# A change to a kernel

A Trainium2 kernel in raw Bass. Each change is traced through the code before it is run; then its result is given, and at the end why.

## The inputs

From the reference program:

~~~python
kernel_name = 'mk_gnn_preln_d4_gnn_r16_098c9e'
~~~

The reference program's inputs, by name, type and shape:

~~~text
x: float32 [3125, 256]
src: int32 [103125]
dst: int32 [103125]
edge_weight: float32 [103125]
L0_gnn_W1: float32 [256, 256]
L0_gnn_W2: float32 [256, 256]
L0_gnn_b: float32 [256]
L1_gnn_W: float32 [256, 256]
L1_gnn_b: float32 [256]
L1_gnn_W1: float32 [256, 256]
L1_gnn_b1: float32 [256]
L1_gnn_W2: float32 [256, 256]
L1_gnn_b2: float32 [256]
L2_gnn_W0: float32 [256, 256]
L2_gnn_b0: float32 [256]
L2_gnn_W1: float32 [256, 256]
L2_gnn_b1: float32 [256]
L2_gnn_gamma: float32 [256]
L2_gnn_beta: float32 [256]
L3_gnn_W: float32 [256, 256]
L3_gnn_attn_l: float32 [4, 64]
L3_gnn_attn_r: float32 [4, 64]
~~~

## The kernel

This version passes the check below. Parts that the changes do not touch are left out, as marked.

~~~python
import concourse.bass as bass
from concourse import mybir
import math
from contextlib import ExitStack
F32 = mybir.dt.float32
I32 = mybir.dt.int32
BF16 = mybir.dt.bfloat16
F32R = mybir.dt.float32r
ALU = mybir.AluOpType
ACT = mybir.ActivationFunctionType
AX = mybir.AxisListType
P = 128
N = 3125
D = 256
NT = -(-N // P)
NP = NT * P
E = 103125
EC = -(-E // P)
EP = EC * P
SH = 64
WS = 3 * SH
SB = 8
G = 26
NG = EC // G
GS = 8
# ... lines 26 to 34 stand in the diff
LONG = 8
CELLS = NP * NP
TAIL = 24
KF = EP + EC
MANY = 256
LN_EPS = 1e-5
H = 4
HD = D // H
FW = HD + 1
def skewed(eng, n, main, late=None, begun=False):
    late = late or (lambda k, s, r: None)
    if not begun:
        main(0, 0, 0)
    with eng.Fori(0, (n - 1) // 2) as i:
        main(2 * i + 1, 1, i)
        late(2 * i, 0, i)
        main(2 * i + 2, 0, i + 1)
        late(2 * i + 1, 1, i)
    if n % 2 == 0:
        main(n - 1, 1, n // 2 - 1)
        late(n - 2, 0, n // 2 - 1)
        late(n - 1, 1, n // 2 - 1)
    else:
        late(n - 1, 0, n // 2)
# ... lines 59 to 72 left out
class Chain:
    def __init__(self, eng, sem):
        self.eng, self.sem, self.n, self.rounds = eng, sem, 0, 0
    def do(self, ins):
        self.n += 1
        ins.then_inc(self.sem, 1)
    def after(self):
        self.eng.wait_ge(self.sem, self.rounds + self.n)
    def run(self, n, per, tile):
        start = self.n
        def counted(k, s, r):
            self.n, self.rounds = start, k * per
            tile(k, s, r)
            assert self.n - start == per, self.n - start
        skewed(self.eng, n, counted)
# ... lines 88 to 94 stand in the diff
        if name not in sems:
            sems[name] = ctx.enter_context(nc.semaphore(name))
        return sems[name]
# ... lines 98 to 104 stand in the diff
        counts_t = nc.dram_tensor("counts_t", [NT, P, NT, P], BF16)
        x1 = nc.dram_tensor("x_kept", [P, NT, D], F32)
        psum = ctx.enter_context(nc.psum_tensor("psum", [P, 8, 512], F32))
        xs = sb("xs", [P, NT, D])
        hx = sb("hx", [P, NT, D + 1])
        ident = sb("ident", [P, P])
# ... lines 111 to 117 left out
        shared = Shared()
        shared.most = sb("most", [P, 1])
# ... lines 120 to 123 left out
            ch.after()
        def aggregate_stats(ch):
            for t in range(NT):
                ch.do(ch.eng.bn_aggr(mv[:, t, :], stats[:, t, :]))
# ... lines 128 to 133 stand in the diff
        shared.counts, shared.counts_b, shared.counts_t, shared.x1 = counts, counts_b, counts_t, x1
        shared.psum, shared.xs = psum, xs
        shared.hx, shared.ident, shared.rso = hx, ident, rso
        shared.dinv, shared.rstd, shared.shift = dinv, rstd, shift
        shared.stats = stats
        shared.mv, shared.eps, shared.layernorm_stats = mv, eps, layernorm_stats
        shared.aggregate_stats, shared.sems = aggregate_stats, sems
        big = sb("big", [P, NT * H * FW])
        small = sb("small", [P, 4 * D])
        shared.big, shared.small = big, small
        shared.acc = big[:, 0:2 * NP].rearrange("p (o s) -> p o s", o=2)
        shared.wz = small[:, 0:2 * D].rearrange("p (c o) -> p c o", c=2)
        shared.wo = small[:, 2 * D:4 * D].rearrange("p (c o) -> p c o", c=2)
        shared.bz = sb("bz", [P, 2])
        phase_edges_and_l0(nc, sem, sb, shared)
        phase_l123(nc, sem, sb, shared, out)
def phase_edges_and_l0(nc, sem, sb, a):
    psum, xs, hx, ident, rso, dinv = a.psum, a.xs, a.hx, a.ident, a.rso, a.dinv
    rstd, shift, mv, eps = a.rstd, a.shift, a.mv, a.eps
    table, keyflat = a.table.ap(), a.keyflat.ap()
# ... lines 154 to 156 left out
    with ctx:
        def buf(name, shape, dt=F32):
            return sb(name, shape, dt, ctx)
        def pieces(flat, *shapes):
            at, got = 0, []
            for dt, *shape in shapes:
                n = -(-math.prod(shape) * (2 if dt == BF16 else 4) // 4)
                assert at + n <= flat.shape[-1], (at, n, flat.shape)
                t = flat[:, at:at + n]
                t = t if dt == F32 else t.bitcast(dt)
                names = "abcd"[:len(shape)]
                got.append(t.rearrange(f"p ({' '.join(names)}) -> p {' '.join(names)}", **dict(zip(names, shape))))
                at += n
            return got
        tk = buf("tk", [P, 2, NT, P, 2])
        zero = tk[:, 1, :, :, :].rearrange("p j d c -> p (j d c)")
# ... lines 173 to 176 left out
        wt = region[:, 2, :].rearrange("p (j s) -> p j s", j=NT)
        srci, ahead, key, fl, sent, red = pieces(
            region[:, :, :].rearrange("p a n -> p (a n)"), (I32, EC), (I32, 4 * EC),
# ... lines 180 to 190 stand in the diff
        ewt = buf("ewt", [P, EC])
        col = buf("l1col", [P, 10])
        bc = buf("bc", [P, 2, D])
        idxT = buf("idxT", [P, EC], I32)
        valT = buf("valT", [P, EC, 2])
        io = buf("io", [P, P])
        identb = buf("identb", [P, P], BF16)
        zbb = buf("zbb", [P, 512], BF16)
        st = buf("st", [P, 6])
        sti = buf("sti", [1, 1], I32)
        gmm = buf("gmm", [GR * NGS, 2])
        ends, endi = buf("ends", [1, 2, NGS]), buf("endi", [1, 2, NGS], I32)
# ... lines 203 to 215 left out
        away, flat = e1[:, :].rearrange("p (s e) -> p s e", s=2), sq[:, 0:P]
# ... lines 217 to 222 left out
        ranks = g1[0:1, 0:NGS]
        st1, mv1 = buf("st1", [P, 6]), buf("mv1", [P, 2])
        ln1 = buf("ln1", [P, 4])
# ... lines 226 to 239 stand in the diff
        block = ctx.enter_context(nc.Block())
# ... lines 241 to 255 stand in the diff
            eng.dma_start(wl1, a.w1[0:2 * D, :].rearrange("(c p) o -> p c o", p=P)).then_inc(sem("ld3"), 16)
            eng.dma_start(wo[:, :, :], a.w1[2 * D:3 * D, :].rearrange("(c p) o -> p c o", p=P)).then_inc(sem("ld3"), 16)
# ... lines 258 to 270 stand in the diff
            def load(k, s, r):
                eng.wait_ge(sem("tv"), 7 * k + 7)
                eng.sem_inc(sem("pass"), 1)
                eng.wait_ge(sem("ct"), k + 1)
                eng.sem_inc(sem("pass"), 1)
                eng.wait_ge(sem("wt"), k + 1)
                eng.sem_inc(sem("pass"), 1)
# ... lines 278 to 283 left out
                eng.sem_inc(sem("pass"), 1)
# ... lines 285 to 297 left out
        def _(eng):
            made = [0]
            def do(ins):
# ... lines 301 to 324 stand in the diff
                    eng.wait_ge(sem("cleared"), tiles)
                    eng.sem_inc(sem("pass"), 1)
# ... lines 327 to 333 stand in the diff
                        rests += 1
                    eng.indirect_dma_start(out=table, out_offset=bass.IndirectOffsetOnAxis(idxT[:, c:c + 1], 0),
                                           in_=valT[:, c, :], in_offset=None).then_inc(sem(f"scat{n % 2}"), 16)
                    if n and c == min(EC - 1, GS * g + (6 if n < NGS - 3 else 2)):
                        finish(n - 1)
            finish(NGS - 1)
        @block.vector
# ... lines 341 to 350 stand in the diff
            after()
            do(eng.tensor_reduce(st[:, 0:3], fl, AX.X, ALU.max))
            after()
            do(eng.tensor_tensor(st[:, 3:4], st[:, 0:1], st[:, 2:3], ALU.max))
            do(eng.tensor_scalar(st[:, 4:5], st[:, 1:2], float(LONG), None, ALU.mult))
            after()
            do(eng.scalar_tensor_tensor(out=st[:, 5:6], in0=st[:, 3:4], scalar=float(EP // SH + 1), in1=st[:, 4:5],
# ... lines 358 to 386 stand in the diff
                do(eng.tensor_copy(ends[:, :, :], endi[:, :, :]))
# ... lines 388 to 395 stand in the diff
                def equal(m, b):
                    out = eq[:, m % 2, :, :].rearrange("p f (j e) -> p f j e", j=SB)
                    eng.wait_ge(sem("we"), 8 * (c * blocks + b) + m + 1)
                    eng.wait_ge(sem("ef"), 8 * (c * blocks + b) + m + 1)
                    eng.tensor_tensor(out, kbp[:, s, :].unsqueeze(1).unsqueeze(1).to_broadcast([P, 2, SB, P]),
                                      overlap(win[:, s, :, SB * m:SB * m + P]), ALU.is_equal).then_inc(sem("eq"), 1)
                def weigh(m, b):
                    eng.wait_ge(sem("eq"), 8 * (c * blocks + b) + m + 1)
                    eng.wait_ge(sem("wf"), 8 * (c * blocks + b) + m + 1)
                    eng.tensor_tensor(many(wF[:, m % 2, :]), many(eq[:, m % 2, 0, :]),
                                      overlap(ewp[:, s, SB * m:SB * m + P]), ALU.mult).then_inc(sem("we"), 1)
                eng.wait_ge(sem(f"base{s}"), 32 * (c // 2) + 32)
                with eng.Fori(0, blocks) as b:
                    eng.wait_ge(sem(f"inp{s}"), (c // 2) * blocks + b + 1)
                    equal(0, b)
                    for m in range(1, SH // SB):
                        equal(m, b)
                        weigh(m - 1, b)
# ... lines 414 to 422 stand in the diff
                    do(eng.tensor_reduce(red[:, i, :], p.rearrange("p (j e) -> p e j", j=512 // P), AX.X, ALU.add))
                after()
                do(eng.scalar_tensor_tensor(out=red[:, 0, :], in0=red[:, 0, :], scalar=1.0, in1=away[:, s, :], op0=ALU.min, op1=ALU.mult))
                do(eng.tensor_tensor(red[:, 2, :], red[:, 2, :], ewb[:, s, :], ALU.add))
                after()
# ... lines 428 to 445 stand in the diff
            do(eng.tensor_copy(lob, t1))
            do(eng.tensor_copy(hib, t0))
            after()
            tile_k = io[0:1, 0:NT].unsqueeze(2).to_broadcast([1, NT, NGS])
# ... lines 450 to 473 left out
            eng.wait_ge(sem("io2"), 1)
            def onehot(g, s, r):
                cols = lambda t: t[:, bass.ds(G * g, G)].unsqueeze(1)
                if not (isinstance(g, int) and g == 0):
                    eng.wait_ge(sem("hfree"), g)
                eng.tensor_tensor(hlo[:, s, :, :], cols(lob).to_broadcast([P, P, G]), io2, ALU.is_equal).then_inc(sem("hot"), 1)
# ... lines 480 to 511 left out
            after()
            eng.sem_inc(sem("scaled"), 1)
            eng.wait_ge(sem("fold"), 1)
            do(eng.tensor_copy(wz[:, :, :].rearrange("p c o -> p (c o)"), pwz))
# ... lines 516 to 522 stand in the diff
            after()
            eng.sem_inc(sem("ab"), 2)
            eng.sem_inc(sem("af"), 3)
            ch2 = Chain(eng, sem("dve2"))
            begun = ch.n
            def step(cur, prev, last=False):
# ... lines 529 to 537 left out
                def itself(w):
                    eng.tensor_tensor(w, w, ident[:, :], ALU.add).then_inc(sem("diag"), 1)
# ... lines 540 to 574 left out
                if cur:
# ... lines 576 to 591 left out
                    eng.sem_inc(sem("pass"), 1)
                    do(eng.bn_stats(st1[:, :], row(xs, at)))
                    after()
                    eng.sem_inc(sem("pass"), 1)
# ... lines 596 to 609 left out
                    assert ch.n == begun + 13, ch.n - begun
                if last:
                    own()
            overlapped(eng, step)
# ... lines 614 to 620 stand in the diff
                eng.dma_start(d.rearrange("(p c) -> p c", p=w), sent[0:w, :]).then_inc(sem("flat"), 16)
            eng.wait_ge(sem("key"), 1)
            eng.dma_start(kf(keyflat[KF:KF + EP]), key).then_inc(sem("flat"), 16)
# ... lines 624 to 636 stand in the diff
                    eng.wait_ge(sem(f"free{s}"), (c // 2) * blocks + b + 1)
                    for to, t, off in ((win[:, s, 0, :], keyflat, SH * b + (KF + e + 1)),
                                       (win[:, s, 1, :], keyflat, (KF + e - SH) - SH * b),
                                       (ewin[:, s, :], a.ew, SH * b + (e + 1))):
                        eng.dma_start(to[:, 0:P + SH - 1], window(t, off)).then_inc(sem(f"win{s}"), 16)
                    eng.wait_ge(sem(f"base{s}"), 32 * (c // 2) + 32)
# ... lines 643 to 651 stand in the diff
            eng.activation(shift[:, :], mv[:, :, 1], ACT.Sqrt, bias=eps[:, :]).then_inc(sem("stat_r"), 1)
            eng.wait_ge(sem("stat_r"), 2)
            eng.activation(od2[:, 0, :], od2[:, 1, :], ACT.Sqrt).then_inc(sem("stat_r"), 1)
            eng.sem_inc(sem("ct"), 2)
            eng.sem_inc(sem("wt"), 2)
            eng.wait_ge(sem("scaled"), 1)
            for t in range(NT):
# ... lines 659 to 665 stand in the diff
                w = min(4, NT - 4 * g)
                eng.wait_ge(sem("tc"), 7 * k + g + 1)
                if g == 0 and not (isinstance(k, int) and k == 0):
# ... lines 669 to 671 left out
            def normal(k, to):
# ... lines 673 to 677 left out
                eng.sem_inc(sem("pass"), 1)
                eng.activation(to[:, :], xs[:, bass.ds(tile_at(k), 1), :].rearrange("p a d -> p (a d)"), ACT.Relu,
                               bias=ln1[:, 3:4], scale=ln1[:, 2:3]).then_inc(sem("g1"), 1)
            def step(cur, prev, last=False):
# ... lines 682 to 696 left out
                eng.sem_inc(sem("pass"), 1)
                eng.dma_start(counts[bass.ds(at, 1), :, :, :].rearrange("a p j d -> (a p) j d"), cs).then_inc(sem("cs_out"), 16)
# ... lines 699 to 705 left out
                eng.sem_inc(sem("pass"), 1)
                eng.dma_start(counts_t[:, :, bass.ds(at, 1), :].rearrange("j p k s -> p (j k) s"), ct).then_inc(sem("ct_out"), 16)
# ... lines 708 to 713 left out
                eng.sem_inc(sem("pass"), 1)
                eng.dma_start(counts_b[bass.ds(at, 1), :, :, :].rearrange("a p j d -> (a p) j d"), cb).then_inc(sem("cb_out"), 16)
# ... lines 716 to 723 left out
        @block.tensor
        def _(eng):
            mm = lambda o, l, r_, st, sp: eng.matmul(o, l, r_, start=st, stop=sp, skip_group_check=True)
# ... lines 727 to 733 stand in the diff
                def same(m, b):
                    eng.wait_ge(sem("eq"), 8 * (c * blocks + b) + m + 1)
                    for f, p in ((0, pF), (1, pB)):
                        for h in range(SB * P // 512):
                            last = mm(p, identb[:, :], eq[:, m % 2, f, 512 * h:512 * h + 512], False, False)
                    last.then_inc(sem("ef"), 1)
                def weights(m, b):
                    eng.wait_ge(sem("we"), 8 * (c * blocks + b) + m + 3)
                    for h in range(SB * P // 512):
                        last = mm(pW, ident[:, :], wF[:, m % 2, 512 * h:512 * h + 512], False, False)
                    last.then_inc(sem("wf"), 1)
                first = zeros(True, False)
                if c == 0:
                    first[1].then_inc(sem("ef"), 2)
                    first[2].then_inc(sem("wf"), 2)
                with eng.Fori(0, blocks) as b:
                    same(0, b)
                    for m in range(1, SH // SB):
                        same(m, b)
# ... lines 753 to 769 stand in the diff
                for c in range(G):
                    last = mm(ph, hlo[:, s, :, c], hhi[:, s, :, :, c].rearrange("p a n -> p (a n)"), False, False)
                last.then_inc(sem("hfree"), 1)
            skewed(eng, NG, degrees)
            mm(ph, identb[:, :], zbb[:, 0:4 * NT], False, True).then_inc(sem("deg"), 1)
            eng.wait_ge(sem("ld3"), 96)
            for m in range(2):
                for c in range(2):
                    mm(pwz[:, m * D:(m + 1) * D], wl1[:, c, m * P:(m + 1) * P], wl1[:, 2 + c, :], c == 0, c == 1)
            for m in range(2):
# ... lines 780 to 786 stand in the diff
                    o = (j - 4 * g) * P
                    last = eng.transpose(pC[:, g % 3, o:o + P], tk[:, s, j, :, 0], ident[:, :])
                last.then_inc(sem("tc"), 1)
# ... lines 790 to 844 left out
            eng.wait_ge(sem("cols"), QB)
# ... lines 846 to 849 left out
def phase_l12(nc, sem, sb, a, f):
    psum, xs, hx, ident = a.psum, a.xs, a.hx, a.ident
    flat2 = lambda t: t.rearrange("p a d -> p (a d)")
    with ExitStack() as ctx:
# ... lines 854 to 860 left out
        first = lambda g: min(4 * g, 3 * g + 4)
# ... lines 862 to 864 left out
        rows = lambda t: min(P, N - t * P)
# ... lines 866 to 890 left out
        w3, at, prod = buf("l3w", [P, 2, D + 2 * H]), buf("l3at", [P, 2, D]), buf("l3prod", [P, 2, D])
# ... lines 892 to 895 left out
        pT3, pF = psum[:, 4:6, 0:D], psum[:, 6:8, 0:D + 2 * H]
# ... lines 897 to 899 left out
        def _(eng):
            eng.dma_start(w[:, :, :], a.w2.rearrange("(c p) o -> p c o", p=P)).then_inc(s_("par"), 16)
            eng.dma_start(b1[:, :], a.vecs[3:4, :].to_broadcast([P, D])).then_inc(s_("par"), 16)
            eng.dma_start(col[:, :], a.cols).then_inc(s_("par"), 16)
            for n in range(NQ * JC):
# ... lines 905 to 912 left out
                if n == 2 * NB:
                    eng.wait_ge(m_("x"), (NT + 1) // 2)
                    eng.dma_start(a.x1.ap(), xs[:, :, :]).then_inc(s_("kept"), 16)
                if n == NB:
                    eng.dma_start(w3[:, :, 0:D], a.w3.rearrange("(c p) o -> p c o", p=P)).then_inc(s_("par3"), 16)
                    for i in range(2):
                        eng.dma_start(at[:, i, :], a.vecs[6 + i:7 + i, :].to_broadcast([P, D])).then_inc(s_("par3"), 16)
# ... lines 920 to 924 left out
        def _(eng):
            eng.wait_ge(s_("edge"), 1)
            eng.partition_all_reduce(f.edges[:, :], f.edge[:, :], P, bass.bass_isa.ReduceOp.max).then_inc(s_("edges"), 1)
        @block.scalar
        def _(eng):
# ... lines 930 to 935 left out
            def columns_of(n):
                for i, two in pairs_of(n):
                    eng.wait_ge(m_("T"), 2 * n + i + 1)
                    w = len(two) * P
                    eng.activation(acc[:, :, over(two)], pA[:, 0:2 * w].rearrange("p (c s) -> p c s", c=2), ACT.Copy).then_inc(m_("hT"), 1)
            def first_normal(n):
# ... lines 942 to 945 left out
                for t in tiles(n):
                    eng.activation(hx[:, t, 0:D], xs[:, t, :], ACT.Relu, bias=sh[:, t:t + 1], scale=rs[:, t:t + 1]).then_inc(m_("hx"), 1)
# ... lines 948 to 974 left out
            def feats(t):
                eng.wait_ge(s_("F"), t + 1)
                eng.activation(f.ftx[:, t, :, 0:HD], pF[:, t % 2, 0:D].rearrange("p (h d) -> p h d", h=H), ACT.Copy)
                eng.activation(f.sc[:, t, :], pF[:, t % 2, D:D + 2 * H], ACT.Copy).then_inc(s_("sc"), 1)
# ... lines 979 to 985 left out
            for g in range(NQ):
                eng.wait_ge(s_("ln"), g + 1)
                for i, t in enumerate(tiles(g)):
                    if t >= NH:
                        eng.wait_ge(s_("T3"), t - NH + 1)
                    eng.activation(h3[:, t % NH, :], xs[:, t, :], ACT.Relu, bias=sh[:, t:t + 1], scale=rs[:, t:t + 1]).then_inc(s_("h"), 1)
# ... lines 992 to 1002 left out
        def _(eng):
            mm = lambda o, l, r_, st, sp: eng.matmul(o, l, r_, start=st, stop=sp, skip_group_check=True)
# ... lines 1005 to 1061 left out
            for n in range(NQ * JC):
                g, j0 = n // JC, JC * (n % JC)
                cols = len(batch(g)) * P
# ... lines 1065 to 1283 left out
def l2_exact(nc, sem, sb, a, f):
    psum, xs, hx, ident = a.psum, a.xs, a.hx, a.ident
    flat2 = lambda t: t.rearrange("p a d -> p (a d)")
    with ExitStack() as ctx:
# ... lines 1288 to 1294 left out
        rows = lambda t: min(P, N - t * P)
# ... lines 1296 to 1306 left out
        w3, at, prod = buf("l3xw", [P, 2, D + 2 * H]), buf("l3xat", [P, 2, D]), buf("l3xprod", [P, 2, D])
# ... lines 1308 to 1312 left out
        pT3, pF = psum[:, 4:6, 0:D], psum[:, 6:8, 0:D + 2 * H]
# ... lines 1314 to 1380 left out
        def _(eng):
            mm = lambda o, l, r_, st, sp: eng.matmul(o, l, r_, start=st, stop=sp, skip_group_check=True)
# ... lines 1383 to 1402 left out
            for n in range(NQ * JC):
                g, j0 = n // JC, JC * (n % JC)
                cols = real(g)
# ... lines 1406 to 1578 left out
RANGES = [(0, 7), (7, 6), (13, 6), (19, 6), (19, 3), (22, 3)]
# ... lines 1580 to 1625 left out
    def sem(name):
        if name not in sems:
            sems[name] = ctx.enter_context(nc.semaphore(name))
        return sems[name]
    return sem
def cleared(nc, handles):
# ... lines 1632 to 1638 left out
    def sem(name):
        if name not in sems:
            sems[name] = left.pop()
        return sems[name]
    return sem
def l3_fast(nc, sem, sb, a, f, out):
    psum, xs, hx, ident = a.psum, a.xs, a.hx, a.ident
# ... lines 1646 to 1648 left out
    with ExitStack() as ctx:
# ... lines 1650 to 1667 left out
        pieces = lambda r: [(0, width(r))] if width(r) <= 512 else [(0, half(r)), (half(r), width(r))]
        span = lambda r: slice(RANGES[r][0], RANGES[r][0] + RANGES[r][1])
        ROWS_AT, TURN_AT, DIVIDE_AT, FINISH_AT, STORE_AT = 6, 3, 6, 10, 16
        WIDE_AT = (17, 20)
        block = ctx.enter_context(nc.Block())
        @block.sync
        def _(eng):
# ... lines 1675 to 1681 left out
            for p, (i, r) in enumerate(PASSES):
                t0, nt = RANGES[r]
                for k in range(NT):
# ... lines 1685 to 1694 left out
                    if p + 1 < len(PASSES) and k in WIDE_AT:
                        i2, r2 = PASSES[p + 1]
                        h, lo, n2 = 2 * i2 + WIDE_AT.index(k), RANGES[r2][0] * P, RANGES[r2][1] * P
# ... lines 1698 to 1853 left out
def l3_tail(nc, sem, sb, a, out):
    xs, o = a.xs, a.hx[:, :, 0:D]
    s_ = lambda n: sem("l3t_" + n)
    with ExitStack() as ctx:
# ... lines 1858 to 1881 left out
        def _(eng):
            full = lambda t0, t1: eng.dma_start(out[t0 * P:t1 * P, :].rearrange("(t p) d -> p t d", p=P), xs[:, t0:t1, :])
            for c, t in enumerate(parts):
                eng.wait_ge(s_("x"), c + 1)
                full(t.start, min(t.stop, NT - 1)).then_inc(s_("out"), 16)
            eng.dma_start(out[(NT - 1) * P:N, :], xs[0:N - (NT - 1) * P, NT - 1, :]).then_inc(s_("out"), 16)
            eng.wait_ge(s_("out"), 16 * (len(parts) + 1))
def l3_general(nc, sem, sb, a, ftx, sc, sc02, rr):
    psum, hx, ident = a.psum, a.hx, a.ident
    rows = nc.dram_tensor("rows", [2 * H, NP], F32)
# ... lines 1892 to 1894 left out
    with ExitStack() as ctx:
# ... lines 1896 to 1903 left out
        x1, x2, some = buf("x1", [P, NT, H]), buf("x2", [P, NT, H]), buf("some", [P, NT, H])
# ... lines 1905 to 1908 left out
        def _(eng):
            eng.wait_ge(s_("rtook"), 2 + 7)
            eng.dma_start(rows.ap(), rsb[:, :]).then_inc(s_("rows"), 16)
            eng.wait_ge(s_("rows"), 16)
            for h in range(H):
                eng.dma_start(a1[:, h, :], rows.ap()[h:h + 1, :].to_broadcast([P, NP])).then_inc(s_("a1"), 16)
# ... lines 1915 to 1924 left out
        def _(eng):
            eng.sem_inc(s_("mb"), 1)
            def mask(k, s, r):
                eng.wait_ge(s_(f"cm{s}"), 16 * r + 16)
                eng.wait_ge(s_("top"), k + 1)
                eng.sem_inc(s_("pass"), 1)
                eng.tensor_scalar(mb[:, s, :], cm[:, s, :, :].rearrange("p j s -> p (j s)"), 0.0, -BIG,
                                  ALU.is_equal, ALU.mult).then_inc(s_("mb"), 1)
            skewed(eng, NT, mask)
        @block.vector
        def _(eng):
# ... lines 1936 to 1938 left out
            def reduce(k, s, r):
# ... lines 1940 to 1942 left out
                eng.sem_inc(s_("pass"), 1)
                for h in range(H):
# ... lines 1945 to 1947 left out
                    eng.sem_inc(s_("pass"), 1)
                eng.tensor_copy(flat2(top[:, bass.ds(k, 1), :]), mx[:, s, :]).then_inc(s_("top"), 1)
# ... lines 1950 to 1973 left out
    with ExitStack() as ctx:
# ... lines 1975 to 1987 left out
        def _(eng):
            def head(h, u, i):
# ... lines 1990 to 1993 left out
                def load(cur, prev):
                    if cur:
                        k, s, half = cur
                        eng.wait_ge(s_("pm"), NT * h + k + (2 if isinstance(k, int) else 1))
# ... lines 1998 to 2002 left out
        def _(eng):
            def head(h, u, i):
                def step(cur, prev):
                    if cur:
                        k, s, half = cur
                        eng.wait_ge(s_(f"rb{u}"), 32 * i + 32)
                        eng.wait_ge(s_("mm"), NT * h + k + (4 if isinstance(k, int) else 1))
                        eng.activation(t4[:, s, :], rb[:, u, 0, :], ACT.Identity,
                                       bias=flat2(sc[:, bass.ds(k, 1), bass.ds(h, 1)])).then_inc(s_("t1"), 1)
# ... lines 2012 to 2018 left out
        def _(eng):
            eng.sem_inc(s_("ev"), 2)
            eng.sem_inc(s_("pm"), 2)
            def head(h, u, i):
# ... lines 2023 to 2038 left out
                eng.wait_ge(s_("mm"), NT * h + NT + 4)
# ... lines 2040 to 2055 left out
        def _(eng):
            eng.sem_inc(s_("mm"), 4)
            def head(h, u, i):
                def step(cur, prev):
                    if cur:
# ... lines 2061 to 2068 left out
                        last.then_inc(s_("mm"), 1)
                ring4(eng, step)
            heads(eng, head)
def kernel(**inp):
# ... lines 2073 to 2076 left out
    g = {k: np.asarray(v) for k, v in inp.items()}
    a = {}
    a["x"] = g["x"]
# ... lines 2080 to 2088 stand in the diff
                                                     "L2_gnn_beta")]).reshape(10, P).T.copy()
    a["w0"] = np.concatenate([g["L0_gnn_W1"], g["L0_gnn_W2"]])
    a["w1"] = np.concatenate([g["L1_gnn_W"].T, g["L1_gnn_W1"], g["L1_gnn_W2"]])
    a["w2"] = np.concatenate([g["L2_gnn_W0"].T, g["L2_gnn_W1"].T])
# ... lines 2093 to 2098 left out
~~~

## The check

Each version is built for the chip and then run in the instruction-level simulator with its race detector on. The run must end, and the outputs must be finite and agree with the reference within bounds. A version can fail by a data race, a semaphore race, a deadlock, NaN or inf, wrong values, a read of memory that it has not written, or a refusal by the build. The simulator fills memory that was never written with NaN and refuses most reads of bytes that still belong to an earlier tile.

## Change 1, to the kernel above

~~~diff
--- before.py
+++ after.py
@@ -26,9 +26,11 @@
 GR = 1
 NGS = -(-EC // GS)
 GROWS = -(-GR * NGS // 8) * 8
-QB = -(-EC // P)
-SPACING = [(0, 28, 1), (112, 224, 2), (336, 448, 4), (448, 560, 3), (672, EC, 2)]
-assert NG * G == EC and P % GS == 0 and SH % SB == 0
+S0 = EC % P
+QB = 1 + EC // P
+FWN = SH + S0 + SH
+FIRST_CODE, LATER_CODE = 28, 112
+assert NG * G == EC and P % GS == 0 and SH % SB == 0 and GR == 1
 ENDS, ENDS_AT = 3, 48
 ORDER = [*range(ENDS_AT), *range(NGS - ENDS, NGS), *range(ENDS_AT, NGS - ENDS)]
 TURNS = {NT - 3: NT - 1, NT - 2: NT - 3, NT - 1: NT - 2}
@@ -88,7 +90,7 @@
         self.n, self.rounds = start + n * per, 0
 class Shared:
     pass
-def build(nc, x_in, src, dst, ew, iota, spot, dstg, vecs, cols, w0, w1, w2, w3, out):
+def build(nc, x_in, src, dst, ew, first, firstw, iota, spot, dstg, vecs, cols, w0, w1, w2, w3, out):
     ctx = ExitStack()
     sems = {}
     def sem(name):
@@ -98,7 +100,7 @@
     with ctx:
         def sb(name, shape, dt=F32, c=ctx):
             return c.enter_context(nc.sbuf_tensor(name, shape, dt))
-        table = nc.dram_tensor("table", [CELLS + EP, 2], F32)
+        table = nc.dram_tensor("table", [CELLS + EP + P * P, 2], F32)
         keyflat = nc.dram_tensor("keyflat", [KF + 2 * EP + TAIL * EC], F32)
         counts = nc.dram_tensor("counts", [NT, P, NT, P], F32)
         counts_b = nc.dram_tensor("counts_b", [NT, P, NT, P], BF16)
@@ -128,6 +130,7 @@
             ch.after()
         shared.x_in, shared.src, shared.dst = x_in, src, dst
         shared.ew, shared.iota, shared.spot, shared.dstg = ew, iota, spot, dstg
+        shared.first, shared.firstw = first, firstw
         shared.vecs, shared.cols, shared.w0 = vecs, cols, w0
         shared.w1, shared.w2, shared.w3 = w1, w2, w3
         shared.table, shared.keyflat = table, keyflat
@@ -180,11 +183,13 @@
             (F32, EC), (F32, 3, EC), (F32, EC), (F32, 3, P))
         dsti, dst1, dst64, dst512 = (ahead[:, n:n + EC] for n in (0, 1, SH, LONG * SH))
         t0, t1, f0 = fl[:, 0, :].bitcast(I32), fl[:, 1, :].bitcast(I32), fl[:, 2, :]
-        eq, wF, win, ewin, kb, ewb = pieces(
+        eq, wF, win, ewin, kb, ewb, win_o, kb_o, away_o, red_o = pieces(
             acc[:, :, :].rearrange("p t d -> p (t d)"), (BF16, 2, 2, SB * P), (F32, 2, SB * P), (F32, 2, 2, WS),
-            (F32, 2, WS), (F32, 2, P), (F32, 2, P))
-        io2, hlo, lob, hib = pieces(hx[:, :, :].rearrange("p t d -> p (t d)"), (BF16, P, G), (BF16, 2, P, G),
-                                    (BF16, EC), (BF16, EC))
+            (F32, 2, WS), (F32, 2, P), (F32, 2, P), (F32, 2, S0 + SH - 1), (F32, S0), (F32, S0), (F32, 3, S0))
+        io2, hlo, lob, hib, first, firstw = pieces(
+            hx[:, :, :].rearrange("p t d -> p (t d)"), (BF16, P, G), (BF16, 2, P, G), (BF16, EC), (BF16, EC),
+            (I32, 2, FWN), (F32, S0 + S0 + SH - 1))
+        ewb_o, ewin_o = firstw[:, 0:S0], firstw[:, S0:S0 + S0 + SH - 1]
         wl1, hhi, wsp, dstg = pieces(tk[:, 0, :, :, :].rearrange("p j d c -> p (j d c)"), (F32, 4, D),
                                      (BF16, 2, 4, NT * G), (BF16, 3, EC), (I32, GS * P // GR))
         hhi = hhi.rearrange("p s a (n c) -> p s a n c", n=NT)
@@ -226,14 +231,15 @@
         pF, pB, pW = psum[:, 0, :], psum[:, 1, :], psum[:, 2, :]
         pt = psum[:, 3, 0:3 * P].rearrange("p (n e) -> p n e", n=3)
         kbp, ewp = psum[:, 4:6, 0:P], psum[:, 4:6, P:P + WS]
-        ph = psum[:, 6, 0:4 * NT]
+        ph_, ph = psum[:, 6, :], psum[:, 6, 0:4 * NT]
         pg = psum[:, 7, :]
         pq = psum[:, 0, 0:D + 1]
         pab, pe = psum[:, 1, :], psum[:, 1, 0:D]
         pC = psum[:, 2:5, :]
         pL = psum[:, 5:8, :]
         pwz, pbz = psum[:, 4, :], psum[:, 5, 0:2]
-        columns = lambda c: min(P, EC - c * P)
+        ends_at = lambda i: ph_[0:1, NGS * i:NGS * (i + 1)]
+        chunk_of = lambda c: 0 if c < S0 else 1 + (c - S0) // P
         def blocks_of(eng):
             eng.wait_ge(sem("shift"), 1)
             return eng.value_load(sti[0:1, 0:1], min_val=1, max_val=EP // SH + 1)
@@ -241,15 +247,22 @@
         @block.sync
         def _(eng):
             rows = lambda t: t.rearrange("(p c) -> p c", p=P)
-            eng.dma_start(srci, rows(a.src[0:EP])).then_inc(sem("ld"), 16)
             reach = bass.AP(tensor=a.dst.tensor, offset=a.dst.offset, ap=[[EC, P], [1, EC + LONG * SH]])
             eng.dma_start(ahead[:, 0:EC + LONG * SH], reach).then_inc(sem("ld"), 16)
+            eng.dma_start(dstg[0:GROWS, :], a.dstg).then_inc(sem("ldg"), 16)
+            eng.dma_start(srci, rows(a.src[0:EP])).then_inc(sem("lds"), 16)
             eng.dma_start(ewt[:, :], rows(a.ew[0:EP])).then_inc(sem("ldm"), 16)
-            eng.dma_start(dstg[0:GROWS, :], a.dstg).then_inc(sem("ldm"), 16)
             eng.dma_start(io[:, :], a.iota).then_inc(sem("ldm"), 16)
-            eng.dma_start(flat, a.spot).then_inc(sem("ldm"), 16)
+            tz = table[0:CELLS, :].rearrange("(k p c) w -> k p (c w)", k=NT, p=P)
+            def clear(k, s, r):
+                if s or not isinstance(k, int) or k:
+                    eng.wait_ge(sem(f"ztab{1 - s}"), 16 * (r + 1 if s else r))
+                    eng.sem_inc(sem("cleared"), 1)
+                eng.dma_start(tz[bass.ds(k, 1), :, :].rearrange("a p c -> (a p) c"), zero).then_inc(sem(f"ztab{s}"), 16)
+            eng.wait_ge(sem("zero"), 1)
+            clear(0, 0, 0)
+            clear(1, 1, 0)
             eng.wait_ge(sem("zero"), 2)
-            eng.wait_ge(sem("win0"), 48)
             eng.dma_start(xs[:, 0:NT - 1, :], a.x_in[0:(NT - 1) * P, :].rearrange("(t p) d -> p t d", p=P)).then_inc(sem("ldx"), 16)
             eng.dma_start(xs[0:N - (NT - 1) * P, NT - 1, :], a.x_in[(NT - 1) * P:N, :]).then_inc(sem("ldx"), 16)
             eng.dma_start(wl0[:, :, :], a.w0.rearrange("(c p) o -> p c o", p=P)).then_inc(sem("ld3"), 16)
@@ -258,13 +271,10 @@
             eng.dma_start(col[:, :], a.cols).then_inc(sem("ld3"), 16)
             for n in range(2):
                 eng.dma_start(bc[:, n, :], a.vecs[n:n + 1, :].to_broadcast([P, D])).then_inc(sem("ld3"), 16)
-            tz = table[0:CELLS, :].rearrange("(k p c) w -> k p (c w)", k=NT, p=P)
-            def clear(k, s, r):
-                if s or not isinstance(k, int):
-                    eng.wait_ge(sem(f"ztab{1 - s}"), 16 * (r + 1 if s else r))
-                    eng.sem_inc(sem("cleared"), 1)
-                eng.dma_start(tz[bass.ds(k, 1), :, :].rearrange("a p c -> (a p) c"), zero).then_inc(sem(f"ztab{s}"), 16)
-            skewed(eng, NT, clear)
+            with eng.Fori(0, (NT - 3) // 2) as i:
+                clear(2 * i + 2, 0, i + 1)
+                clear(2 * i + 3, 1, i + 1)
+            clear(NT - 1, 0, NT // 2)
             eng.wait_ge(sem("ztab0"), 16 * (NT - NT // 2))
             eng.sem_inc(sem("cleared"), 1)
             eng.wait_ge(sem("need"), 1)
@@ -301,24 +311,24 @@
                 made[0] += 1
                 ins.then_inc(sem("pool"), 1)
             do(eng.memset(sent, -1.0))
+            eng.memset(zero, 0.0).then_inc(sem("zero"), 1)
             do(eng.memset(ident[:, :], 0.0))
             do(eng.memset(zbb[:, :], 0.0))
             do(eng.memset(eps[:, :], LN_EPS))
             eng.wait_ge(sem("pool"), made[0])
-            eng.memset(zero, 0.0).then_inc(sem("zero"), 1)
-            eng.memset(xs[:, NT - 1, :], 0.0).then_inc(sem("zero"), 1)
             do(eng.affine_select(out=ident[:, :], in_=ident[:, :], compare_op=ALU.not_equal, fill=1.0,
                                  base=0, pattern=[[-1, P]], channel_multiplier=1))
             eng.wait_ge(sem("pool"), made[0])
             eng.tensor_copy(identb[:, :], ident[:, :]).then_inc(sem("const"), 1)
+            eng.memset(xs[:, NT - 1, :], 0.0).then_inc(sem("zero"), 1)
             def finish(n):
                 eng.wait_ge(sem(f"scat{n % 2}"), sum(16 * min(GS, EC - GS * h) for h in ORDER[n % 2:n + 1:2]))
                 eng.sem_inc(sem("done"), 1)
             late, rests = 20, 0
             chunks = 0
             for n, g in enumerate(ORDER):
-                if GS * g // P >= chunks:
-                    chunks = GS * g // P + 1
+                if chunk_of(min(EC, GS * g + GS) - 1) >= chunks:
+                    chunks = chunk_of(min(EC, GS * g + GS) - 1) + 1
                     eng.wait_ge(sem("cols"), chunks)
                 if g < late:
                     tiles = eng.value_load(clr[0:1, g:g + 1], min_val=1, max_val=NT)
@@ -327,7 +337,7 @@
                 elif g == late:
                     eng.wait_ge(sem("cleared"), NT)
                 for c in range(GS * g, min(EC, GS * g + GS)):
-                    if any(lo <= c < hi and c % every == every - 1 for lo, hi, every in SPACING):
+                    if c < FIRST_CODE or c >= LATER_CODE and c % 2:
                         if rests:
                             eng.wait_ge(sem("rest"), rests)
                         eng.memset(rest[:, :], 0.0).then_inc(sem("rest"), 1)
@@ -341,10 +351,14 @@
         def _(eng):
             ch = Chain(eng, sem("dve"))
             do, after = ch.do, ch.after
-            eng.wait_ge(sem("ld"), 32)
-            do(eng.scalar_tensor_tensor(out=key, in0=dsti, scalar=float(NP), in1=srci, op0=ALU.mult, op1=ALU.add))
-            after()
-            eng.sem_inc(sem("key"), 1)
+            eng.wait_ge(sem("win_o"), 48)
+            at_key = lambda out, lo, n: do(eng.scalar_tensor_tensor(out=out, in0=first[:, 1, lo:lo + n], scalar=float(NP),
+                                                                    in1=first[:, 0, lo:lo + n], op0=ALU.mult, op1=ALU.add))
+            at_key(win_o[:, 0, :], SH + 1, S0 + SH - 1)
+            at_key(win_o[:, 1, :], 0, S0 + SH - 1)
+            at_key(kb_o, SH, S0)
+            do(eng.scalar_tensor_tensor(out=away_o, in0=flat[:, 0:S0], scalar=float(CELLS + EP), in1=kb_o, op0=ALU.add, op1=ALU.subtract))
+            eng.wait_ge(sem("ld"), 16)
             do(eng.tensor_tensor(fl[:, 0, :], dsti, dst1, ALU.is_gt))
             do(eng.tensor_tensor(fl[:, 1, :], dsti, dst64, ALU.is_equal))
             do(eng.tensor_tensor(fl[:, 2, :], dsti, dst512, ALU.is_equal))
@@ -358,29 +372,29 @@
                                         op0=ALU.mult, op1=ALU.max))
             after()
             eng.sem_inc(sem("run"), 1)
+            eng.wait_ge(sem("lds"), 16)
+            do(eng.scalar_tensor_tensor(out=key, in0=dsti, scalar=float(NP), in1=srci, op0=ALU.mult, op1=ALU.add))
             eng.wait_ge(sem("run_t"), 1)
             do(eng.tensor_reduce(st[0:1, 0:1], pg[0:1, 0:P], AX.X, ALU.max))
             after()
+            eng.sem_inc(sem("key"), 1)
             do(eng.tensor_scalar(sti[:, :], st[0:1, 0:1], 1.0, None, ALU.max))
             after()
             eng.sem_inc(sem("shift"), 1)
             eng.sem_inc(sem("free0"), 1)
             eng.sem_inc(sem("free1"), 1)
             eng.sem_inc(sem("we"), 2)
+            eng.sem_inc(sem("we_o"), 2)
+            eng.wait_ge(sem("ldg"), 16)
+            do(eng.tensor_reduce(gmm[:, 0:1], dstg[0:NGS, :], AX.X, ALU.max))
+            do(eng.tensor_reduce(gmm[:, 1:2], dstg[0:NGS, :], AX.X, ALU.min))
+            after()
+            eng.sem_inc(sem("run"), 1)
             blocks = blocks_of(eng)
-            def extremes():
-                eng.wait_ge(sem("ldm"), 64)
-                do(eng.tensor_reduce(gmm[:, 0:1], dstg[0:GR * NGS, :], AX.X, ALU.max))
-                do(eng.tensor_reduce(gmm[:, 1:2], dstg[0:GR * NGS, :], AX.X, ALU.min))
-                after()
-                eng.sem_inc(sem("run"), 1)
             def reach():
                 eng.wait_ge(sem("run_t"), 2)
-                of4 = lambda i: pg[0:1, GR * NGS * i:GR * NGS * (i + 1)].rearrange("p (g r) -> p g r", r=GR)
-                do(eng.tensor_reduce(ends[:, 0, :], of4(0), AX.X, ALU.max))
-                do(eng.tensor_reduce(ends[:, 1, :], of4(1), AX.X, ALU.min))
-                after()
-                do(eng.tensor_copy(endi[:, :, :], ends[:, :, :]))
+                for i, op in ((0, ALU.max), (1, ALU.min)):
+                    do(eng.tensor_copy(endi[:, i, :], ends_at(i)))
                 after()
                 do(eng.tensor_scalar(endi[:, :, :], endi[:, :, :], 7, None, ALU.logical_shift_right))
                 after()
@@ -388,8 +402,48 @@
                 after()
                 do(eng.tensor_scalar(clr[:, :], ends[:, 0, :], 1.0, None, ALU.add))
                 after()
+            def opening():
+                some = SB * S0
+                by_shift = lambda t: t.rearrange("p (j e) -> p j e", j=SB)
+                def overlap(t):
+                    return bass.AP(tensor=t.tensor, offset=t.offset, ap=[*t.ap[:-1], [1, SB], t.ap[-1]])
+                def equal(m, b):
+                    eng.wait_ge(sem("we_o"), 8 * b + m + 1)
+                    eng.wait_ge(sem("ef_o"), 8 * b + m + 1)
+                    eng.tensor_tensor(eq[:, m % 2, :, 0:some].rearrange("p f (j e) -> p f j e", j=SB),
+                                      kb_o.unsqueeze(1).unsqueeze(1).to_broadcast([P, 2, SB, S0]),
+                                      overlap(win_o[:, :, SB * m:SB * m + S0]), ALU.is_equal).then_inc(sem("eq_o"), 1)
+                def weigh(m, b):
+                    eng.wait_ge(sem("eq_o"), 8 * b + m + 1)
+                    eng.wait_ge(sem("wf_o"), 8 * b + m + 1)
+                    eng.tensor_tensor(by_shift(wF[:, m % 2, 0:some]), by_shift(eq[:, m % 2, 0, 0:some]),
+                                      overlap(ewin_o[:, SB * m:SB * m + S0]), ALU.mult).then_inc(sem("we_o"), 1)
+                after()
+                with eng.Fori(0, blocks) as b:
+                    eng.wait_ge(sem("win_o"), 48 * b + 48)
+                    equal(0, b)
+                    for m in range(1, SH // SB):
+                        equal(m, b)
+                        weigh(m - 1, b)
+                    weigh(SH // SB - 1, b)
+                    eng.drain()
+                    eng.sem_inc(sem("free_o"), 1)
+                reach()
+                eng.wait_ge(sem("sums_o"), 1)
+                for i, p in enumerate((pB, pF, pW)):
+                    do(eng.tensor_reduce(red_o[:, i, :], p[:, 0:some].rearrange("p (j e) -> p e j", j=SB), AX.X, ALU.add))
+                after()
+                do(eng.scalar_tensor_tensor(out=red_o[:, 0, :], in0=red_o[:, 0, :], scalar=1.0, in1=away_o, op0=ALU.min, op1=ALU.mult))
+                do(eng.tensor_scalar(valT[:, 0:S0, 0], red_o[:, 1, :], 1.0, None, ALU.add))
+                do(eng.tensor_tensor(valT[:, 0:S0, 1], red_o[:, 2, :], ewb_o, ALU.add))
+                after()
+                do(eng.tensor_tensor(idxT[:, 0:S0], red_o[:, 0, :], kb_o, ALU.add))
+                after()
+                eng.sem_inc(sem("cols"), 1)
+                eng.wait_ge(sem("win_o"), 48 * blocks + 48)
+                eng.sem_inc(sem("pass"), 1)
             def dedupe(c):
-                s, n = c % 2, columns(c)
+                s = c % 2
                 many = lambda t: t.rearrange("p (j e) -> p j e", j=SB)
                 def overlap(t):
                     return bass.AP(tensor=t.tensor, offset=t.offset, ap=[*t.ap[:-1], [1, SB], t.ap[-1]])
@@ -414,9 +468,7 @@
                     weigh(SH // SB - 1, b)
                     eng.drain()
                     eng.sem_inc(sem(f"free{s}"), 1)
-                if c == 0:
-                    eng.wait_ge(sem("ldm"), 64)
-                do(eng.scalar_tensor_tensor(out=away[:, s, :], in0=flat, scalar=float(CELLS + c * P * P), in1=kb[:, s, :],
+                do(eng.scalar_tensor_tensor(out=away[:, s, :], in0=flat, scalar=float(CELLS + S0 * P + c * P * P), in1=kb[:, s, :],
                                             op0=ALU.add, op1=ALU.subtract))
                 eng.wait_ge(sem("sums"), c + 1)
                 for i, p in enumerate((pB, pF, pW)):
@@ -428,18 +480,16 @@
                 do(eng.tensor_tensor(red[:, 0, :], red[:, 0, :], kb[:, s, :], ALU.add))
                 after()
                 eng.sem_inc(sem("red"), 1)
-                if c == 0:
-                    reach()
                 eng.wait_ge(sem("turned"), c + 1)
-                to = slice(c * P, c * P + n)
-                do(eng.tensor_copy(idxT[:, to], pt[:, 0, 0:n]))
-                do(eng.tensor_scalar(valT[:, to, 0], pt[:, 1, 0:n], 1.0, None, ALU.add))
-                do(eng.tensor_copy(valT[:, to, 1], pt[:, 2, 0:n]))
+                to = slice(S0 + c * P, S0 + c * P + P)
+                do(eng.tensor_copy(idxT[:, to], pt[:, 0, :]))
+                do(eng.tensor_scalar(valT[:, to, 0], pt[:, 1, :], 1.0, None, ALU.add))
+                do(eng.tensor_copy(valT[:, to, 1], pt[:, 2, :]))
                 after()
                 eng.sem_inc(sem("cols"), 1)
-            extremes()
+            opening()
             dedupe(0)
-            dedupe(1)
+            eng.wait_ge(sem("ldm"), 32)
             do(eng.tensor_scalar(t0, srci, 7, None, ALU.logical_shift_right))
             do(eng.tensor_scalar(t1, srci, 127, None, ALU.bitwise_and))
             after()
@@ -516,7 +566,7 @@
             do(eng.tensor_tensor(bz[:, :], pbz, col[:, 2:4], ALU.add))
             after()
             eng.sem_inc(sem("tv"), 14)
-            for c in range(2, QB):
+            for c in range(1, QB - 1):
                 dedupe(c)
             do(eng.tensor_reduce(a.most[:, :], valT[:, :, 0], AX.X, ALU.max))
             do(eng.memset(acc[:, :, :], 0.0))
@@ -614,7 +664,10 @@
         @block.scalar
         def _(eng):
             kf = lambda t: t.rearrange("(p c) -> p c", p=P)
-            eng.wait_ge(sem("pool"), 4)
+            eng.dma_start(first, a.first).then_inc(sem("win_o"), 16)
+            eng.dma_start(firstw, a.firstw).then_inc(sem("win_o"), 16)
+            eng.dma_start(flat, a.spot).then_inc(sem("win_o"), 16)
+            eng.wait_ge(sem("pool"), 1)
             for d in (keyflat[0:EP], keyflat[KF + EP:KF + 2 * EP]):
                 eng.dma_start(kf(d), sent).then_inc(sem("flat"), 16)
             for d, w in ((keyflat[EP:KF], 1), (keyflat[KF + 2 * EP:KF + 2 * EP + TAIL * EC], TAIL)):
@@ -624,13 +677,13 @@
             eng.wait_ge(sem("flat"), 80)
             blocks = blocks_of(eng)
             def windows(c):
-                s, e = c % 2, c * P * P
+                s, e = c % 2, S0 * P + c * P * P
                 cut = lambda t, off: t[off:off + P * P].rearrange("(p e) -> p e", e=P)
                 def window(t, off):
                     base = t[bass.ds(off, P)]
                     return bass.AP(tensor=base.tensor, offset=base.offset, ap=[[P, P], [1, P + SH - 1]])
                 if c > 1:
-                    eng.wait_ge(sem("cols"), c - 1)
+                    eng.wait_ge(sem("cols"), c)
                 eng.dma_start(kb[:, s, :], cut(keyflat, KF + e)).then_inc(sem(f"base{s}"), 16)
                 eng.dma_start(ewb[:, s, :], cut(a.ew, e)).then_inc(sem(f"base{s}"), 16)
                 with eng.Fori(0, blocks) as b:
@@ -643,9 +696,17 @@
                     eng.activation(kbp[:, s, :], kb[:, s, :], ACT.Copy)
                     eng.wait_ge(sem(f"win{s}"), 48 * ((c // 2) * blocks + b) + 48)
                     eng.activation(ewp[:, s, 0:P + SH - 1], ewin[:, s, 0:P + SH - 1], ACT.Copy).then_inc(sem(f"inp{s}"), 1)
+            def following(to, t, off):
+                base = t[bass.ds(off, P)]
+                reach = bass.AP(tensor=base.tensor, offset=base.offset, ap=[[S0, P], [1, S0 + SH - 1]])
+                eng.dma_start(to, reach).then_inc(sem("win_o"), 16)
+            with eng.Fori(0, blocks) as b:
+                eng.wait_ge(sem("free_o"), b + 1)
+                following(win_o[:, 0, :], keyflat, SH * b + (KF + SH + 1))
+                following(win_o[:, 1, :], keyflat, (KF - SH - SH) - SH * b)
+                following(ewin_o, a.ew, SH * b + (SH + 1))
             windows(0)
-            windows(1)
-            eng.wait_ge(sem("ldm"), 64)
+            eng.wait_ge(sem("ldm"), 32)
             eng.activation(io2, io[:, :].unsqueeze(2).to_broadcast([P, P, G]), ACT.Copy).then_inc(sem("io2"), 1)
             eng.wait_ge(sem("stat"), 1)
             eng.activation(od3[:, 0, :], od2[:, 0, :], ACT.Sqrt).then_inc(sem("stat_r"), 1)
@@ -659,7 +720,7 @@
                 eng.activation(hx[:, t, 0:D], xs[:, t, :], ACT.Relu, bias=od3[:, 1, t:t + 1], scale=od3[:, 0, t:t + 1])\
                    .then_inc(sem("u"), 1)
             eng.wait_ge(sem("tv"), 14)
-            for c in range(2, QB):
+            for c in range(1, QB - 1):
                 windows(c)
             eng.sem_inc(sem("abfree"), 1)
             def take(k, g):
@@ -727,7 +788,34 @@
             eng.wait_ge(sem("const"), 1)
             eng.wait_ge(sem("run"), 1)
             eng.transpose(pg[0:1, 0:P], st[:, 5:6], ident[:, :]).then_inc(sem("run_t"), 1)
+            eng.wait_ge(sem("run"), 2)
+            for i in range(2):
+                last = eng.transpose(ends_at(i), gmm[:, i:i + 1], ident[0:NGS, 0:NGS])
+            last.then_inc(sem("run_t"), 1)
             blocks = blocks_of(eng)
+            def opening():
+                some = SB * S0
+                def zeros(st, sp):
+                    return [mm(t, identb[:, :], zbb[:, :], st, sp) for t in (pF, pB, pW)]
+                def same(m, b):
+                    eng.wait_ge(sem("eq_o"), 8 * b + m + 1)
+                    for f, p in ((0, pF), (1, pB)):
+                        last = mm(p[:, 0:some], identb[:, :], eq[:, m % 2, f, 0:some], False, False)
+                    last.then_inc(sem("ef_o"), 1)
+                def weights(m, b):
+                    eng.wait_ge(sem("we_o"), 8 * b + m + 3)
+                    mm(pW[:, 0:some], ident[:, :], wF[:, m % 2, 0:some], False, False).then_inc(sem("wf_o"), 1)
+                begun = zeros(True, False)
+                begun[1].then_inc(sem("ef_o"), 2)
+                begun[2].then_inc(sem("wf_o"), 2)
+                with eng.Fori(0, blocks) as b:
+                    same(0, b)
+                    for m in range(1, SH // SB):
+                        same(m, b)
+                        weights(m - 1, b)
+                    weights(SH // SB - 1, b)
+                zeros(False, True)[2].then_inc(sem("sums_o"), 1)
+                eng.wait_ge(sem("cols"), 1)
             def dedupe(c):
                 def zeros(st, sp):
                     return [mm(t, identb[:, :], zbb[:, :], st, sp) for t in (pF, pB, pW)]
@@ -753,17 +841,12 @@
                         weights(m - 1, b)
                     weights(SH // SB - 1, b)
                 zeros(False, True)[2].then_inc(sem("sums"), 1)
-                if c == 0:
-                    eng.wait_ge(sem("run"), 2)
-                    for i in range(2):
-                        last = eng.transpose(pg[0:1, GR * NGS * i:GR * NGS * (i + 1)], gmm[:, i:i + 1], ident[0:GR * NGS, 0:GR * NGS])
-                    last.then_inc(sem("run_t"), 1)
                 eng.wait_ge(sem("red"), c + 1)
                 for i in range(3):
                     last = eng.transpose(pt[:, i, :], red[:, i, :], ident[:, :])
                 last.then_inc(sem("turned"), 1)
+            opening()
             dedupe(0)
-            dedupe(1)
             mm(ph, identb[:, :], zbb[:, 0:4 * NT], True, False).then_inc(sem("hfree"), 1)
             def degrees(g, s, r):
                 eng.wait_ge(sem("hot"), 4 * g + 4)
@@ -780,7 +863,7 @@
                 for c in range(2):
                     last = mm(pbz[:, m:m + 1], wl1[:, 2 + c, m * P:(m + 1) * P], col[:, c:c + 1], c == 0, c == 1)
             last.then_inc(sem("fold"), 1)
-            for c in range(2, QB):
+            for c in range(1, QB - 1):
                 dedupe(c)
             def turn(k, s, g):
                 for j in range(4 * g, min(NT, 4 * g + 4)):
@@ -2080,9 +2163,14 @@
     a["src"] = np.concatenate([g["src"], np.full(EP - E, NP - 1, np.int32)])
     a["dst"] = np.concatenate([g["dst"], np.full(EP - E, NP - 1, np.int32), NP + np.arange(EC, dtype=np.int32)])
     a["ew"] = np.concatenate([g["edge_weight"], np.zeros(EP - E + EP + TAIL * EC, np.float32)])
+    ahead = [np.concatenate([np.full(SH, pad, np.int32), a[n]]) for n, pad in (("src", 0), ("dst", -1))]
+    a["first"] = np.stack([np.stack([t[S0 * p:S0 * p + FWN] for t in ahead]) for p in range(P)])
+    a["firstw"] = np.stack([np.concatenate([a["ew"][S0 * p:S0 * p + S0], a["ew"][S0 * p + 1:S0 * p + S0 + SH]]) for p in range(P)])
     a["iota"] = np.tile(np.arange(P, dtype=np.float32), (P, 1))
     a["spot"] = np.arange(P * P, dtype=np.float32).reshape(P, P)
-    a["dstg"] = np.concatenate([g["dst"], np.full(GROWS * GS * P // GR - E, NP - 1, np.int32)]).reshape(GROWS, GS * P // GR)
+    by_col = np.concatenate([a["dst"][0:S0 * P].reshape(P, S0).T, a["dst"][S0 * P:EP].reshape(EC - S0, P),
+                             np.full((GROWS * GS - EC, P), NP - 1, np.int32)])
+    a["dstg"] = by_col.reshape(GROWS, GS * P)
     a["vecs"] = np.stack([g["L0_gnn_b"], g["L1_gnn_b2"], g["L2_gnn_b0"], g["L2_gnn_b1"], g["L2_gnn_gamma"],
                           g["L2_gnn_beta"], g["L3_gnn_attn_l"].reshape(D), g["L3_gnn_attn_r"].reshape(D)])
     a["cols"] = np.stack([g[n].reshape(2, P) for n in ("L1_gnn_b", "L1_gnn_b1", "L2_gnn_b0", "L2_gnn_gamma",
~~~

### Trace

1. The diff, hunk by hunk.
- Constants: S0 = 806 % 128 = 38, QB = 7, FWN = 166. SPACING goes, FIRST_CODE and LATER_CODE come.
- build and Shared: new inputs `first` and `firstw`; `table` grows by P*P rows.
- Pieces: win_o, kb_o, away_o, red_o in acc; first, firstw in hx.
- PSUM: `ends_at` sits in bank 6.
- sync: loads split over ld, ldg, lds, ldm; two clears come ahead of the x loads; the win0 wait goes.
- gpsimd: the memset of `zero` moves up, that of xs down; chunks go by `chunk_of`.
- vector: keys of the first 38 columns are computed directly, key is later, `opening()` is new, dedupe runs 6 chunks.
- scalar: three DMAs on win_o, `pool` wait 4 becomes 1, `following` loop.
- tensor: ends transposes move up, `opening()` is new.
- host: first, firstw, dstg by column.

2. Space. acc holds 2*3200 = 6400 words. The old pieces take 2048+2048+768+384+256+256 = 5760; the new take 202+38+38+114 = 392, so 6152. hx holds 25*257 = 6425; 1664+3328+403+403+332+139 = 6269. The `assert at + n <= flat.shape[-1]` holds for both.

3. Indices. `at_key(win_o[:, 0, :], SH + 1, S0 + SH - 1)` reads 65..165 of 166. The largest window index is 56+7+37 = 100 of 101. With `kb_o` added back, `away_o` reaches CELLS+EP+127*128+37, below the new end CELLS+EP+16384, and that is under 2^24, so exact in fp32. Chunk 5 ends at 4864+98304 = 103168 = EP.

4. Clears. clear(0) does not wait; clear(1) waits ztab0 >= 16. The loop has 11 trips: trip 0 waits ztab1 >= 16 and ztab0 >= 32; the middle trip i = 5 waits ztab1 >= 96 and ztab0 >= 112; trip 10 waits ztab1 >= 176 and ztab0 >= 192. clear(24) waits ztab1 >= 192, met by k = 1,3..23. The end waits ztab0 >= 208, 13 clears. `cleared` reaches 24+1 = 25 = NT.

5. `zero` >= 1: can the xs memset be the one that meets it? Each Q7 core runs the queue in order and an instruction completes on all eight, so the earlier memset counts first. By the same order `pool` >= 1 is the memset of `sent`, which the scalar DMAs read.

6. Dropping `pool` >= 4 took the scalar engine's direct wait for eps. Is `bias=eps[:, :]` still ordered? The Pool engine waits `pool` for all four memsets before the copy that increments `const`; tensor waits `const` and then increments `run_t`; vector waits `run_t` before `eng.sem_inc(sem("key"), 1)`; scalar waits `key`. The chain closes it.

7. The removed win0 wait guarded xs, wl0 and the other loads. xs is its own tensor, and its last tile waits `zero` >= 2. Where wl0 lies is in left-out lines, so nothing is concluded there.

8. Vector start. `eng.wait_ge(sem("win_o"), 48)` needs all three scalar DMAs in full, so first, firstw and flat have landed. Then come, in order:
`at_key(kb_o, SH, S0)`
`do(eng.scalar_tensor_tensor(out=away_o, in0=flat[:, 0:S0], scalar=float(CELLS + EP), in1=kb_o, op0=ALU.add, op1=ALU.subtract))`.
`at_key` is a lambda around `do`, which only attaches an increment of `dve`. Does anything wait between the write of kb_o and the read as in1? `after()` is not called here; the next wait is `ld`, after the reader, and the next `after()` stands below the tensor_reduce. The two instructions are adjacent.

9. Does the engine's queue order close it? The Trainium skill's VectorE page says that the pipeline flush after an op does not make a same-engine read-after-write safe, and that a tail just written was read stale, up to about 32 columns. An intervening DVE op or a semaphore removed that; neither stands here, and kb_o is only 38 columns wide. The page's measurement concerns a tensor_copy of the tail and a [P,1] scalar; a stream operand of 38 columns is the same kind of read. The rest of the vector code puts `after()` between such pairs: after the writes of fl before `tensor_reduce(st[:, 0:3], fl, ...)`, after that before `st[:, 3:4]`, and in opening before idxT reads red_o. So nothing orders this pair, on any schedule.

10. Opening's semaphores. we_o starts at 2, ef_o and wf_o at 2 from `begun`. At b = 0, m = 0: we_o >= 1, ef_o >= 1, eq_o to 1. m = 2 needs we_o >= 3, given by weigh(0), and ef_o >= 3 by same(0). At m = 7: we_o >= 8 (weigh 0..5 give 8), ef_o >= 8 (same 0..5 give 8). weights(7) needs we_o >= 10, met by 2+8. At b = 1 the counts shift by 8; on a last trip the vector waits win_o >= 48*blocks, and its trailing wait 48*blocks+48 is met by the last `following`. No cycle appears.

11. PSUM. opening accumulates in banks 0..2, columns 0..303. Vector reads them after `sums_o`; the ends in bank 6 are read after run_t >= 2. Tensor waits cols >= 1 before dedupe and before `ph` is started in bank 6. No bank has two engines unordered.

12. Later counts. `windows(c)` waits cols >= c: opening gives 1, dedupe(c-2) the (c)th. gpsimd needs chunks up to 7 = 1+6. `clr` is written by reach before cols is incremented. ldg covers dstg, lds covers srci, ldm 32 covers ewt and io.

13. Weighing. Space, counts and the clears hold. The fault is the unwaited read of kb_o by the away_o instruction, among the first instructions on the vector engine and independent of timing elsewhere. A race detector should meet it before any value of the output matters. The forecast is a data race on kb_o.

Verdict before the run: it fails with a data race (chance of passing: 6 in 100).

### Result

The version failed with a data race.

~~~text
RaceCondition: Single-core race (core 0)
READ(big) without proper synchronization with prior op WRITE(big) which is DVE instruction #3, but this READ is only synchronized with DVE instructions through #0.
Prior Instruction I-3909 : DVE TensorScalarPtr out=[dt.float32@big_set+5962:[[6500, 128], [1, 38]]] in=[dt.int32@hx_set+6028:[[6425, 128], [1, 38]], 3200, dt.int32@hx_set+5862:[[6425, 128], [1, 38]]] op0=AluOpType.mult reverse0=False op1=AluOpType.add reverse1=False apply_transpose=False is_tensor_scalar_addr=False is_scalar_tensor_tensor=True is_tensor_tensor_scan=False negate_second_output=False  update:S[dve]++1
Current Instruction I-3910 : DVE TensorScalarPtr out=[dt.float32@big_set+6000:[[6500, 128], [1, 38]]] in=[dt.float32@sq_set:[[256, 128], [1, 38]], 10343168, dt.float32@big_set+5962:[[6500, 128], [1, 38]]] op0=AluOpType.add reverse0=False op1=AluOpType.subtract reverse1=False apply_transpose=False is_tensor_scalar_addr=False is_scalar_tensor_tensor=True is_tensor_tensor_scan=False negate_second_output=False  update:S[dve]++1
~~~

## Trying a fix

Steps 8 and 9 found this fault. I-3909, DVE instruction #3, is `at_key(kb_o, SH, S0)`, writing 38 words at 5962 of `big`; I-3910 writes `away_o` at 6000 and reads 5962 as `in1`. The repair needs a wait on `dve` between them.

~~~diff
--- before.py
+++ after.py
@@ -358,4 +358,5 @@
             at_key(win_o[:, 1, :], 0, S0 + SH - 1)
             at_key(kb_o, SH, S0)
+            after()
             do(eng.scalar_tensor_tensor(out=away_o, in0=flat[:, 0:S0], scalar=float(CELLS + EP), in1=kb_o, op0=ALU.add, op1=ALU.subtract))
             eng.wait_ge(sem("ld"), 16)
~~~

The inserted `after()` waits `dve` >= 3, which the three `at_key` instructions supply by themselves, so it cannot block and it shifts no later count. It orders the write of `kb_o` before `away_o` reads it; the other printed vector pairs already have a wait. The risk left is a fault that this one hid: the place of `wl0`, now loaded without the win0 wait, is not printed, nor are other users of the moved loads. Chance of passing: 80 in 100.

The patched version passed the check.

The pass confirms that the unordered read of `kb_o` was the fault, and no second one showed in the simulator; the patched version was not run on a chip. The added `after()` cures it. `away_o` now also waits for the two `win_o` keys, which it does not read. The early key computation stays, and the printed lines show no further pair to mend.

## Why change 1 failed

Program order and the pipeline flush do not make a same-engine read-after-write safe, by the Trainium skill's VectorE page; the reader needs an explicit drain or a wait that covers the writer's completion, on the writer's own semaphore or through a chain of waits. Before the change, `dedupe` read `kb` for `away`, and `kb` came by DMA behind the wait on `base{s}`; for the first 38 columns the change reads `kb_o` instead, which a vector instruction writes.

A chip could be harmed, but this is an inference: the stale reads measured on that page are of a [P,1] scalar operand and of a tail, while this reader streams all 38 columns from the first, so step 9's "the same kind of read" goes beyond them. Stale `kb_o` would give wrong `away_o`, hence wrong scatter rows for edges with an earlier duplicate.

The trace in hindsight. Steps 8 and 9 decided it. Step 8 has one false detail: "the next `after()` stands below the tensor_reduce". It stands above `do(eng.tensor_reduce(st[:, 0:3], fl, AX.X, ALU.max))`, after the three `fl` writes, as step 9 itself says; either way it is below the reader. The recounted sums 6152 and 6269, the 11 clear trips and the `we_o` counts hold. Step 7 leaves `wl0` open, since its place is in left-out lines. The patched version's pass supports steps 4, 10, 11 and 12, whose lines it keeps, in the simulator only.

To carry over. When new instructions are put at the head of a vector stream, check each write and later read of one buffer on that engine, adjacent or not, for an explicit drain or a wait that covers the write's completion, directly or through a chain. A helper that only increments, like `do`, orders nothing until something waits on its count.
